# A change to a kernel

A Trainium2 kernel in raw Bass. Each change is traced through the code before it is run; then its result is given, and at the end why.

## The inputs

From the reference program:

~~~python
kernel_name = 'mk_xattn_ffn_d4_seqx_r4_a3c9ac'
~~~

The reference program's inputs, by name, type and shape:

~~~text
x: float32 [1, 2048, 256]
ctx_768: float32 [1, 1601, 192]
mask_BxS2_bf1: bool [1, 1601]
L0_xattn_Wq: float32 [256, 256]
L0_xattn_bq: float32 [256]
L0_xattn_Wkv: float32 [512, 192]
L0_xattn_bkv: float32 [512]
L0_xattn_Wo: float32 [256, 256]
L0_xattn_bo: float32 [256]
L0_ffn_gate_weight: float32 [16, 256]
L0_ffn_expert_up: float32 [16, 256, 128]
L0_ffn_expert_down: float32 [16, 128, 256]
L0_ffn_shared_up: float32 [256, 512]
L0_ffn_shared_down: float32 [512, 256]
L1_xattn_wq: float32 [256, 256]
L1_xattn_bq: float32 [256]
L1_xattn_wk: float32 [192, 256]
L1_xattn_bk: float32 [256]
L1_xattn_wv: float32 [192, 256]
L1_xattn_bv: float32 [256]
L1_xattn_wo: float32 [256, 256]
L1_xattn_bo: float32 [256]
L1_ffn_router_w: float32 [8, 256]
L1_ffn_w1: float32 [8, 1024, 256]
L1_ffn_b1: float32 [8, 1024]
L1_ffn_w2: float32 [8, 256, 1024]
L1_ffn_b2: float32 [8, 256]
L2_xattn_Wq: float32 [256, 256]
L2_xattn_bq: float32 [256]
L2_xattn_Wk: float32 [256, 192]
L2_xattn_bk: float32 [256]
L2_xattn_Wv: float32 [256, 192]
L2_xattn_bv: float32 [256]
L2_xattn_Wo: float32 [256, 256]
L2_xattn_bo: float32 [256]
L2_ffn_Wg: float32 [256, 8]
L2_ffn_bg: float32 [8]
L2_ffn_We: float32 [8, 256, 256]
L2_ffn_be: float32 [8, 256]
L3_xattn_Wq: float32 [256, 256]
L3_xattn_Wk: float32 [192, 256]
L3_xattn_Wv: float32 [192, 256]
L3_xattn_Wo: float32 [256, 256]
L3_ffn_router_w: float32 [256, 16]
L3_ffn_router_b: float32 [16]
L3_ffn_w_gate: float32 [16, 256, 352]
L3_ffn_w_up: float32 [16, 256, 352]
L3_ffn_w_down: float32 [16, 352, 256]
L3_ffn_sw_gate: float32 [256, 352]
L3_ffn_sw_up: float32 [256, 352]
L3_ffn_sw_down: float32 [352, 256]
~~~

## The kernel

This version passes the check below. Parts that the changes do not touch are left out, as marked.

~~~python
import concourse.bass as bass
from concourse import mybir
from contextlib import ExitStack
T, D, S, DC = 2048, 256, 1601, 192
P = 128
NT = T // P
Q = 512
NQ = T // Q
TPQ = Q // P
NK = (S + P - 1) // P
KREM = S - (NK - 1) * P
NG = 4
CK = [401, 400, 400, 400]
CKO = [0, 401, 801, 1201]
MASKED = -float(2.0 ** 127)
CAP = 320
CT = (CAP + P - 1) // P
# ... lines 18 to 23 left out
ATT = [dict(dh=16, pw=32, hpg=4, nsub=1), dict(dh=16, pw=32, hpg=4, nsub=1),
       dict(dh=32, pw=64, hpg=2, nsub=2), dict(dh=16, pw=32, hpg=4, nsub=1)]
FFN = [dict(E=16, EA=20, ft=[128], gated=False, topk=4),
# ... lines 27 to 32 stand in the diff
    def loop(self, it, first, per):
        self.it, self.first, self.per, self.start = it, first, per, self.n
    def end(self, trips):
        assert self.n - self.start == self.per, (self.sem, self.n - self.start, self.per)
        self.n, self.it = self.start + trips * self.per, None
    def step(self, more=1):
        self.n += more
    def at(self, back=0):
        v = self.n - back
        assert v > 0, self.sem
# ... lines 43 to 55 stand in the diff
    slots = [jobs[cut[k]:cut[k + 1]] for k in range(NK)]
    if first and g < NG - 1:
        d = g + 1
        slots[1] = [("turn_x", d, half) for half in range(2)] + slots[1]
        slots[3] = [("query", d, 0)] + slots[3]
        slots[4] = [("query", d, 1)] + slots[4]
    if not (first and g == 0):
        slots[2].append(("den", (g - 1) % NG))
        slots[5].append(("spread", (g - 1) % NG))
        if g == 0:
# ... lines 66 to 73 stand in the diff
def projection_order(L, part):
    keys, values = [("key", u) for u in range(8)], [("value", v) for v in range(NK)]
    if L == 0:
        return keys[0:4] if part == 0 else [x for pair in zip(keys[4:8], values[0:4]) for x in pair] + values[4:]
    if L == 2:
        return keys if part == 0 else values
    return [x for pair in zip(keys, values[0:8]) for x in pair] + values[8:] if part == 0 else []
class Staging:
    def __init__(self, counts, landed):
        self.counts, self.landed = counts, landed
        self.last, self.n = [None, None], 0
    def take(self, kind):
        buf, before = self.n % 2, self.last[self.n % 2]
# ... lines 87 to 89 left out
        self.last[buf] = (self.counts[kind].sem, self.counts[kind].n,
                          self.landed[kind][buf].sem, self.landed[kind][buf].n)
        return buf, before
def build(nc, A, out):
# ... lines 94 to 96 left out
    q_parts = nc.dram_tensor("q_parts", [3, D, T], bf16, kind="Internal").ap()
    k_parts = nc.dram_tensor("k_parts", [3, D, S], bf16, kind="Internal").ap()
    x_place = nc.dram_tensor("x_place", [PLACES, D], f32, kind="Internal").ap()
    y_place = nc.dram_tensor("y_place", [PLACES, D], f32, kind="Internal").ap()
    m_parts = nc.dram_tensor("m_parts", [4, NG * TPQ * P], bf16, kind="Internal").ap()
    ctx = ExitStack()
    with ctx:
        def sb(name, shape, dt=f32, stack=ctx):
            return stack.enter_context(nc.sbuf_tensor(name, shape, dt))
        def sem(name):
            return ctx.enter_context(nc.semaphore(name))
# ... lines 108 to 119 left out
        ones_row = const_rows[0:1, :].rearrange("p (a b) -> p a b", a=4)
        zero_row, mask_row = const_rows[32:33, 0:S], const_rows[64:65, 0:S]
# ... lines 122 to 140 left out
        with first:
            mask_row_u8 = sb("mask_row_u8", [1, S], u8, first)
        att = ExitStack()
        with att:
            PR = [sb(f"probs{i}", [P, 2, Q], f32, att) for i in range(4)]
            OS = [sb(f"o_sum{i}", [P, Q], f32, att) for i in range(2)]
# ... lines 147 to 155 stand in the diff
            MR = sb("m_rest", [16, P], f32, att)
            MP = sb("m_part", [16, 4, P], bf16, att)
            QK = [sb(f"qk{i}", [P, Q], f32, att) for i in range(2)]
            QP = [sb(f"qk_part{i}", [P, 3, Q], bf16, att) for i in range(2)]
            XNC = sb("xn_chunk", [P, TPQ, D], f32, att)
# ... lines 161 to 167 stand in the diff
        small, dense, routing, all_l1 = ExitStack(), ExitStack(), ExitStack(), ExitStack()
        def routing_buffers(tag, stack):
            b = dict(zip("prob sel masked rank within".split(),
                         [sb(f"{n}_{tag}", [P, NT, 16], f32, stack) for n in "prob sel masked rank within".split()]))
            if tag == "s":
                b["t4"] = [sb(f"t4_{tag}_{i}", [P, NT, 4], f32, stack) for i in range(6)]
# ... lines 174 to 176 left out
        with tab:
# ... lines 178 to 200 left out
            with dense:
# ... lines 202 to 208 left out
                YG = [sb(f"y_token{i}", [P, D], f32, dense) for i in range(4)]
# ... lines 210 to 227 left out
        PS = ctx.enter_context(nc.psum_tensor("ps", [P, 8, 512], f32))
# ... lines 229 to 253 left out
        s_vm = sem("s_vm")
        s_vj = sem("s_vj")
# ... lines 256 to 261 stand in the diff
        s_sc = sem("s_sc")
        s_pr = sem("s_pr")
# ... lines 264 to 306 left out
        def fence(eng, n):
            n[0] += 1
            eng.drain().then_inc(s_fence, 1)
# ... lines 310 to 315 stand in the diff
            wpad = Count(s_wpad)
            kp, qp = Count(s_kp), Count(s_qp)
            kd, qd = [Count(s) for s in s_kd], [Count(s) for s in s_qd]
            staged = Staging({"key": Count(s_kp), "query": Count(s_qp)},
                             {"key": [Count(s) for s in s_kd], "query": [Count(s) for s in s_qd]})
# ... lines 321 to 323 left out
            def load_attention_weights(L):
                a = ATT[L]
                dh, pw, hpg = a["dh"], a["pw"], a["hpg"]
# ... lines 327 to 333 left out
                for dst, src in keys:
                    sp.dma_start(dst, src).then_inc(s_wk, 16)
                loads = [(WQ[:], A[f"wq{L}"].rearrange("(k p) n -> p k n", p=P)),
                         (WV0[:], A[f"wv{L}"][0:P, :]), (WV1[0:DC - P, :], A[f"wv{L}"][P:DC, :])]
                for j in range(hpg):
                    loads.append((WO[pw * j:pw * j + dh, :, :],
                                  A[f"wo{L}"].rearrange("(g j d) n -> j d g n", g=NG, j=hpg)[j]))
                if L < 3:
                    loads += [(BQ[:], A[f"bq{L}"].rearrange("(m p) -> p m", p=P)),
                              (WV1[DC - P:DC - P + 1, :], A[f"bv{L}"].rearrange("(a n) -> a n", a=1)),
                              (WO[dh:dh + 1, 0, :], A[f"bo{L}"].rearrange("(a n) -> a n", a=1))]
                for dst, src in loads:
# ... lines 346 to 357 stand in the diff
                sp.wait_ge(s_kp, kp.at())
                m, c = u // 4, u % 4
                n = min(Q, S - c * Q)
                dst = k_parts[:, m * P:(m + 1) * P, c * Q:c * Q + n].rearrange("r p t -> p r t")
                sp.dma_start(dst, QP[buf][:, :, 0:n]).then_inc(s_kd[buf], 16)
                kd[buf].step(16)
            def store_query_parts(c, m):
                buf, _ = staged.take("query")
                qp.step()
                sp.wait_ge(s_qp, qp.at())
                dst = q_parts[:, m * P:(m + 1) * P, c * Q:(c + 1) * Q].rearrange("r p t -> p r t")
                sp.dma_start(dst, QP[buf][:]).then_inc(s_qd[buf], 16)
                qd[buf].step(16)
            def wait_landed(counts):
# ... lines 372 to 401 stand in the diff
                mp.step()
                sp.wait_ge(s_mp, mp.at())
                m_dst = m_parts[:, 0:units * P].rearrange("r (u x) -> u r x", u=units)
                sp.dma_start(m_dst, MP[0:units, :, :]).then_inc(s_md, 16)
                md.step(16)
# ... lines 407 to 413 stand in the diff
            sp.dma_start(C1[0:DC - P, :], A["ctx_t"][P:DC, :]).then_inc(s_ctx, 16)
            load_attention_weights(0)
            for c in range(1, NQ):
                sp.dma_start(X[:, c * TPQ:(c + 1) * TPQ, :], x_chunks[c]).then_inc(s_in, 16)
            sp.dma_start(mask_u8[:, 0:NK - 1], A["mask"][:, 0:P * (NK - 1)].rearrange("a (k p) -> p (a k)", p=P),
                         allow_slow_non_contiguous=True).then_inc(s_mask, 16)
            sp.dma_start(mask_u8[0:KREM, NK - 1:NK], A["mask"][:, P * (NK - 1):S].rearrange("a p -> p a"),
# ... lines 421 to 428 left out
            fence(sp, fences)
            load_constant_rows(0)
# ... lines 431 to 438 stand in the diff
                wait_landed(qd)
                load_queries(L, (0, 0), 0)
# ... lines 441 to 443 left out
                load_queries(L, (0, 2), 2)
                if L == 0:
# ... lines 446 to 453 stand in the diff
                    for g in range(NG):
                        if not (first and g == 0):
# ... lines 456 to 490 left out
                def load_expert(e, par):
                    def at(name):
                        return A[name][bass.ds(e, 1)].rearrange("a p x -> (a p) x")
# ... lines 494 to 499 left out
                    full = sum(1 for r in f["ft"] if r == P)
                    sp.dma_start(wd[par][:, 0:full, :].rearrange("p f n -> p (f n)"), at(f"down{L}")).then_inc(s_w[par], 16)
# ... lines 502 to 515 stand in the diff
                        load_expert(par, par)
                    next_keys()
                    with sp.Fori(1, items // 2) as i:
# ... lines 519 to 525 left out
                elif L == 1:
# ... lines 527 to 546 left out
                    with sp.Fori(0, TILES // 2 - 1) as i:
                        loops = ((yc, 2), (tr, 2))
# ... lines 549 to 553 left out
                        for c, per in loops:
                            c.end(TILES // 2 - 1)
                    for j in range(TILES - 3, TILES):
                        store_tile(j, j % 2)
                    tr.step(2)
                    wf.step(TILES)
# ... lines 560 to 566 stand in the diff
                    px.step(2 * NT * 16)
                    sp.wait_ge(s_px, px.at())
                    def load_rows(e, par):
                        rows = x_place.rearrange("(e r) d -> e r d", r=CAP)[bass.ds(e, 1)].rearrange("a r d -> (a r) d")
                        full = (CT - 1) * P
                        sp.dma_start(XE[par][:, 0:CT - 1, :], rows[0:full, :].rearrange("(t p) d -> p t d", p=P))\
                          .then_inc(s_xe[par], 16)
                        sp.dma_start(XE[par][0:CLAST, CT - 1, :], rows[full:CAP, :]).then_inc(s_xe[par], 16)
                    def store_answers(e, par):
                        rows = y_place.rearrange("(e r) d -> e r d", r=CAP)[bass.ds(e, 1)].rearrange("a r d -> (a r) d")
# ... lines 577 to 579 left out
                        sp.dma_start(rows[full:CAP, :], YE[par][0:CLAST, CT - 1, :]).then_inc(s_yd[par], 16)
# ... lines 581 to 589 left out
                    with sp.Fori(1, 8) as i:
                        loops = ((yc, 2 * CT), (tr, 2))
# ... lines 592 to 610 left out
        def _(pool):
# ... lines 612 to 617 left out
            staged = Staging({"key": Count(s_kp), "query": Count(s_qp)},
# ... lines 619 to 628 left out
            def split(qk, qp_, n, done):
                link(pool.tensor_tensor(qk[:, 0:n], qk[:, 0:n], qp_[:, 0, 0:n], ALU.subtract))
                link(pool.tensor_copy(qp_[:, 1, 0:n], qk[:, 0:n]))
                pool.tensor_tensor(qp_[:, 2, 0:n], qk[:, 0:n], qp_[:, 1, 0:n], ALU.subtract).then_inc(done, 1)
# ... lines 633 to 637 left out
            def split_queries():
                buf, before = staged.take("query")
# ... lines 640 to 645 left out
            def clear_values(L):
                link(pool.memset(V[:], 0.0))
                pool.memset(V[:].rearrange("p k (h w) -> p k h w", w=ATT[L]["pw"])
                            [:, :, :, ATT[L]["dh"]:ATT[L]["dh"] + 1], 1.0).then_inc(s_vm, 1)
# ... lines 650 to 667 left out
            for L in range(4):
# ... lines 669 to 695 left out
                if L in (1, 3):
                    pool.dma_start(x_place.rearrange("(a p) d -> p a d", p=P),
                                   zeros[:].unsqueeze(1).to_broadcast([P, PLACES // P, D])).then_inc(s_z, 16)
                if L == 2:
                    clear_values(3)
# ... lines 701 to 706 stand in the diff
                    z.step(16)
                    pool.wait_ge(s_z, z.at())
# ... lines 709 to 751 left out
        def _(act):
# ... lines 753 to 758 left out
            staged = Staging({"key": Count(s_kp), "query": Count(s_qp)},
                             {"key": [Count(s) for s in s_kd], "query": [Count(s) for s in s_qd]})
            vj, vm = Count(s_vj), Count(s_vm)
            sc, pv, o, ot, rd, dv = Count(s_sc), Count(s_pv), Count(s_pv), Count(s_ot), Count(s_rd), Count(s_ot)
# ... lines 763 to 777 left out
            def take(kind):
                buf, before = staged.take(kind)
# ... lines 780 to 783 left out
            def copy_keys(u):
# ... lines 785 to 787 left out
                buf = take("key")
                act.activation(QK[buf][:, 0:n], PS[:, u % 2, 0:n], ACT.Copy)
                act.activation(QP[buf][:, 0, 0:n], PS[:, u % 2, 0:n], ACT.Copy).then_inc(s_kc, 1)
            def copy_values(L, v):
                dh, pw = ATT[L]["dh"], ATT[L]["pw"]
# ... lines 793 to 808 left out
            for L in range(4):
                a = ATT[L]
                dh, pw, hpg, nsub = a["dh"], a["pw"], a["hpg"], a["nsub"]
                npair = hpg // 2
# ... lines 813 to 820 left out
                for m in range(2):
                    qj.step()
                    act.wait_ge(s_qj, qj.at())
                    buf = take("query")
# ... lines 825 to 848 left out
                def copy_sums(g):
                    o.step(NK * npair)
                    act.wait_ge(s_pv, o.at())
                    if ot.n > 1:
                        act.wait_ge(s_ot, ot.at(1))
# ... lines 854 to 896 left out
                if L in (1, 2):
                    for c in range(NQ):
                        ctc.step()
                        act.wait_ge(s_ct, ctc.at())
                        act.activation(combT[:, c * Q:(c + 1) * Q], PS[0:8, c % 2, :], ACT.Copy).then_inc(s_ctc, 1)
# ... lines 902 to 920 left out
                else:
# ... lines 922 to 945 left out
                    if L < 3:
                        loops = ((h, 2 * NQ * len(ft)), (dn, 2 * NT))
# ... lines 948 to 955 left out
                    else:
                        def routed(par):
# ... lines 958 to 960 left out
                            for t, rows in enumerate(ft):
# ... lines 962 to 965 left out
                                act.activation(SG[job[0] % 2][0:rows, 0:CAP],
                                               PS[0:rows, 2 * (job[0] % 2), 0:CAP], ACT.Silu).then_inc(s_sg, 1)
                                job[0] += 1
                        loops = ((h, 2 * len(ft)), (hr, 2 * len(ft)), (tr, 2))
# ... lines 970 to 980 left out
        def _(dve):
# ... lines 982 to 986 left out
            staged = Staging({"key": Count(s_kp), "query": Count(s_qp)},
                             {"key": [Count(s) for s in s_kd], "query": [Count(s) for s in s_qd]})
            sj, md = Count(s_sj), Count(s_md)
            os_ = Count(s_os)
# ... lines 991 to 994 left out
            sf, rx = Count(s_sf), Count(s_rx)
# ... lines 996 to 1035 left out
            def split(qk, parts, n, done):
                link(dve.tensor_tensor(qk[:, 0:n], qk[:, 0:n], parts[:, 0, 0:n], ALU.subtract))
                link(dve.tensor_copy(parts[:, 1, 0:n], qk[:, 0:n]))
                dve.tensor_tensor(parts[:, 2, 0:n], qk[:, 0:n], parts[:, 1, 0:n], ALU.subtract).then_inc(done, 1)
# ... lines 1040 to 1043 left out
            for u in range(4):
                buf, _ = staged.take("key")
# ... lines 1046 to 1052 left out
            for L in range(4):
                a = ATT[L]
                dh, pw, hpg, nsub = a["dh"], a["pw"], a["hpg"], a["nsub"]
                units = hpg * TPQ
                statistics()
                normalize_chunk(0)
                for m in range(2):
                    buf, _ = staged.take("query")
# ... lines 1061 to 1074 left out
                def side(job, it):
                    bank = 5 + njob[0] % 3
# ... lines 1077 to 1083 left out
                    if job[0] == "max":
                        _, g, u, c = job
                        ins = dve.reduce_max(MX4[g % 2][:, u, c:c + 1], PS[:, bank, 0:CK[c]], AX.X)
                        ins.then_inc(s_sf, 1)
                        if u == units - 1 and c == 3:
                            dve.wait_ge(s_sf, sf.at())
                            dve.reduce_max(MX[g % 2][:, 0:units], MX4[g % 2][:, 0:units, :], AX.X).then_inc(s_mx, 1)
                    elif job[0] == "turn":
                        neg, rest = MN[0:units, :], MR[0:units, :]
                        dve.tensor_scalar(neg, PS[0:units, bank, 0:P], -1.0, None, ALU.mult).then_inc(s_sf, 1)
                        dve.wait_ge(s_sf, sf.at())
# ... lines 1095 to 1097 left out
                        dve.tensor_tensor(MP[0:units, 3, :], rest, MP[0:units, 2, :], ALU.subtract).then_inc(s_mp, 1)
                    elif job[0] == "den":
                        g = job[1]
                        if rx.n > 0:
                            dve.wait_ge(s_rx, rx.at(0))
                        rx.step()
                        dve.reciprocal(RD[:, 0:nd], PS[:, bank, 0:nd]).then_inc(s_sf, 1)
                        dve.wait_ge(s_sf, sf.at())
                        dve.sem_inc(s_rd, 1)
                    elif job[0] == "turn_x":
                        _, d, half = job
                        dve.tensor_copy(xnT[:, half, d * Q:(d + 1) * Q], PS[:, bank, :]).then_inc(s_sf, 1)
                    elif job[0] == "query":
                        _, d, m = job
                        buf, before = staged.take("query")
# ... lines 1113 to 1115 left out
                        dve.wait_ge(s_sf, sf.at())
                        dve.sem_inc(s_qe, 1)
                    elif job[0] == "spread":
                        g = job[1]
                        dve.tensor_tensor(OT[:, g, :], OS[g % 2][:], PS[:, bank, :], ALU.mult).then_inc(s_sf, 1)
                        dve.wait_ge(s_sf, sf.at())
                        dve.sem_inc(s_ot, 1)
                    else:
                        t = (it - 1) * TPQ + job[1]
                        x = X[:, bass.ds(t, 1), :].rearrange("p a d -> p (a d)") if not isinstance(t, int) else X[:, t, :]
                        dve.tensor_tensor(x, x, PS[:, bank, 0:D], ALU.add).then_inc(s_sf, 1)
# ... lines 1127 to 1131 left out
                def iteration(it, first, last):
                    njob[0] = 0
                    for g in range(NG):
                        if first and g < NG - 1:
                            normalize_chunk(g + 1)
                        for k, slot in enumerate(side_schedule(g, hpg, first, last)):
                            sides(slot, it)
                            if last and g == NG - 1 and k < NT - TPQ:
                                if k == 0:
                                    dve.wait_ge(s_sf, sf.at())
# ... lines 1142 to 1144 left out
                with dve.Fori(1, NQ - 1) as it:
                    loops = ((sj, per), (sf, per), (md, 64), (v, 4 * 3), (rx, NG))
# ... lines 1147 to 1154 left out
                dve.wait_ge(s_sf, sf.at())
# ... lines 1156 to 1175 left out
                def rank(z, out_, n):
# ... lines 1177 to 1184 left out
                    for d in range(1, n):
                        now = c
                        if d < n - 1:
                            c, _ = later_greater(d + 1)
# ... lines 1189 to 1304 left out
                def fetched(L):
                    buf = YG1 if L == 1 else [q[:] for q in YG]
# ... lines 1307 to 1334 left out
                def expert(e, last=False):
                    for c in range(NQ + 1):
                        if c < NQ and f["gated"]:
                            for t, rows in enumerate(ft):
# ... lines 1339 to 1348 left out
                                dve.tensor_tensor(HT[c % 2][0:rows, t, :], SG[p][0:rows, :],
                                                  PS[0:rows, 2 * p + 1, :], ALU.mult).then_inc(s_hr, 1)
# ... lines 1351 to 1373 left out
                elif L == 1:
                    def copy_hidden():
                        for half in range(2):
                            up.step()
                            dve.wait_ge(s_up, up.at())
                            dve.tensor_copy(HA[:, half * 512:(half + 1) * 512], PS[:, half, :]).then_inc(s_uc, 1)
# ... lines 1380 to 1397 left out
                    with dve.Fori(1, TILES // 2 - 1) as i:
                        loops = [(up, 4), (y, 2), (yd[0], 16), (yd[1], 16), (tr, 2)]
# ... lines 1400 to 1416 left out
                else:
                    EA = f["EA"]
                    if L < 3:
                        with dve.Fori(0, EA // 2 - 1) as i:
                            loops = [(y, 2 * NT), (yf, 2 * NT)]
# ... lines 1422 to 1431 left out
                    else:
# ... lines 1433 to 1442 left out
                        def products(par):
                            for t, rows in enumerate(ft):
# ... lines 1445 to 1450 left out
                                dve.tensor_tensor(HT[par][0:rows, t, 0:CAP], SG[p][0:rows, 0:CAP],
                                                  PS[0:rows, 2 * p + 1, 0:CAP], ALU.mult).then_inc(s_hr, 1)
# ... lines 1453 to 1455 left out
                        with dve.Fori(1, 8) as i:
                            loops = [(y, 2 * CT), (sg, 2 * len(ft)), (h, 2 * len(ft)), (yd[0], 32), (yd[1], 32)]
# ... lines 1458 to 1462 left out
                            for c, p in loops:
                                c.end(7)
# ... lines 1465 to 1468 left out
        def _(pe):
            fences = [0]
# ... lines 1471 to 1477 stand in the diff
            xe, te, yc = [Count(q) for q in s_xe], Count(s_te), Count(s_yc)
            uc, ge = Count(s_uc), Count(s_ge)
            fence(pe, fences)
            def turn_chunk(bank, tile):
# ... lines 1482 to 1500 left out
            def project_key(u, fresh):
# ... lines 1502 to 1506 left out
                o, cols = PS[:, u % 2, 0:n], slice(m * P, (m + 1) * P)
                mm(o, WK0[:, cols], C0[:, c * Q:c * Q + n], start=True, stop=False)
                mm(o, WK1[:, cols], C1[:, c * Q:c * Q + n], start=False, stop=True).then_inc(s_kj, 1)
            def project_value(v, fresh):
# ... lines 1511 to 1518 left out
                mm(o, C1[:, ks_], WV1[:], start=False, stop=True).then_inc(s_vj, 1)
            def project_next(L, part):
                if part == 0:
                    wk.step(16 * (3 if L < 3 else 2))
                    hpg = ATT[L]["hpg"]
# ... lines 1524 to 1530 left out
            for L in range(4):
                a = ATT[L]
                dh, pw, hpg, nsub = a["dh"], a["pw"], a["hpg"], a["nsub"]
                npair, units = hpg // 2, hpg * TPQ
# ... lines 1535 to 1538 left out
                def project_query(bank, c, m):
                    cols = slice(m * P, (m + 1) * P)
                    mm(PS[:, bank, :], WQ[:, 0, cols], xnT[:, 0, c * Q:(c + 1) * Q], start=True, stop=False)
                    return mm(PS[:, bank, :], WQ[:, 1, cols], xnT[:, 1, c * Q:(c + 1) * Q], start=False, stop=True)
                pe.wait_ge(s_wa, wa.at())
                pe.wait_ge(s_xtc, xtc.at())
                for m in range(2):
# ... lines 1546 to 1558 stand in the diff
                def side(job):
                    bank = 5 + njob[0] % 3
                    fresh = njob[0] < 3
                    njob[0] += 1
                    if job[0] == "max":
                        _, g, u, c = job
                        if u == 0 and c == 0:
                            pe.wait_ge(s_ql[g], ql[g].at())
                            pe.wait_ge(s_ks[g], ks[g].at())
                    elif job[0] == "turn_x" and job[2] == 0:
                        xn.step()
                        pe.wait_ge(s_xn, xn.at())
                    elif job[0] == "query" and job[2] == 0:
                        pe.wait_ge(s_sf, turned[0])
                    elif job[0] == "turn":
                        mx.step()
                        pe.wait_ge(s_mx, mx.at())
                    elif job[0] == "den":
                        os_.step()
                        pe.wait_ge(s_os, os_.at())
                    elif job[0] == "spread":
                        rx.step()
                        pe.wait_ge(s_rx, rx.at())
                    elif job[0] == "out" and job[1] == 0:
                        if ot.n > 0:
                            pe.wait_ge(s_ot, ot.at())
                    if njob[0] == 1:
                        if sf.n > 0:
                            pe.wait_ge(s_sf, sf.at(0))
                    elif not fresh:
                        if sf.n > 2:
                            pe.wait_ge(s_sf, sf.at(2))
                    sf.step()
# ... lines 1592 to 1603 stand in the diff
                        for i in range(TPQ):
                            last = mm(PS[:, bank, i * hpg:(i + 1) * hpg], OS[job[1] % 2][:, i * P:(i + 1) * P],
                                      sel[:, 0:hpg], start=True, stop=True)
                    elif job[0] == "spread":
                        for i in range(TPQ):
                            last = pe.transpose(PS[:, bank, i * P:(i + 1) * P], RDX[:, i * P:(i + 1) * P], ident[:])
                        ot.step()
                    elif job[0] == "turn_x":
                        half = job[2]
# ... lines 1613 to 1623 left out
                def scores(g, k, j, i):
                    r = key_rows(k)
                    b = 2 * (pair[0] % 2)
                    if i == 0:
                        if pr.n > 1:
                            pe.wait_ge(s_pr, pr.at(1))
# ... lines 1630 to 1636 stand in the diff
                        pair[0] += 1
                        last.then_inc(s_sc, 1)
                def weigh(g, k):
                    r = key_rows(k)
                    for j in range(npair):
                        use.step()
                        pe.wait_ge(s_pr, use.at())
                        for i in range(2):
                            jj = 2 * j + i
# ... lines 1646 to 1662 left out
                    pe.wait_ge(s_vc, vc.at())
                def iteration(first, last):
# ... lines 1665 to 1682 stand in the diff
                                if k == 1 and not (first and g == 0):
                                    cs.step()
                                    pe.wait_ge(s_os, cs.at())
                                weigh(g, k - 1)
# ... lines 1687 to 1694 stand in the diff
                    for c, p in loops:
                        c.end(NQ - 2)
                iteration(False, True)
                weigh(NG - 1, NK - 1)
# ... lines 1699 to 1733 left out
                if L in (1, 2):
# ... lines 1735 to 1742 left out
                    for t in range(NT):
# ... lines 1744 to 1746 left out
                        mm(PS[:, 4 + t % 4, 0:D], combT[:, t * P:(t + 1) * P], B2[:], start=True, stop=True).then_inc(s_by, 1)
# ... lines 1748 to 1788 left out
                if L == 2:
                    pe.wait_ge(s_yf, yf.at())
                    with pe.Fori(0, 2) as i:
                        loops = [(yf, 64), (w[0], 16), (w[1], 16)]
# ... lines 1793 to 1807 left out
                elif L == 1:
# ... lines 1809 to 1816 left out
                    def project(e, par, ahead=1):
                        pe.wait_ge(s_te, te.at(ahead))
# ... lines 1819 to 1854 left out
                    with pe.Fori(1, TILES // 2) as i:
                        loops = [(xe[0], 16), (xe[1], 16), (te, 2), (uc, 4), (ge, 2)]
# ... lines 1857 to 1878 left out
                else:
                    EA = f["EA"]
                    nw = {0: 32, 3: 48}[L]
                    if L < 3:
                        with pe.Fori(0, EA // 2) as i:
                            loops = [(hr, 2 * NQ * len(ft)), (yf, 2 * NT), (w[0], nw), (w[1], nw)]
# ... lines 1885 to 1890 left out
                    else:
# ... lines 1892 to 1939 left out
                        with pe.Fori(1, 8) as i:
                            loops = [(hr, 2 * len(ft)), (w[0], nw), (w[1], nw), (xe[0], 32), (xe[1], 32),
# ... lines 1942 to 2003 left out
~~~

## The check

Each version is built for the chip and then run in the instruction-level simulator with its race detector on. The run must end, and the outputs must be finite and agree with the reference within bounds. A version can fail by a data race, a semaphore race, a deadlock, NaN or inf, wrong values, a read of memory that it has not written, or a refusal by the build. The simulator fills memory that was never written with NaN and refuses most reads of bytes that still belong to an earlier tile.

## Change 1, to the kernel above

~~~diff
--- before.py
+++ after.py
@@ -27,6 +27,10 @@
        dict(E=8, EA=8, ft=[128] * 8, gated=False, topk=2),
        dict(E=8, EA=8, ft=[], gated=False, topk=2),
        dict(E=16, EA=17, ft=[128, 128, 96], gated=True, topk=2)]
+ROWS = ([(0, 0, 0), (16, 1, 0), (32, 0, 1), (52, 2, 0), (68, 1, 1), (84, 0, 2)],
+        [(64, 0, 0), (80, 1, 0), (96, 0, 1), (0, 2, 0), (16, 1, 1), (32, 0, 2), (48, 2, 1)])
+MROW, MAX_ROWS, ALL_ROWS = (48, 112), ((0, 49), (64, 113)), (100, 116)
+NROWS = len(ROWS[0]) + len(ROWS[1])
 class Count:
     def __init__(self, sem, n=0):
         self.sem, self.n, self.it, self.per, self.first = sem, n, None, 0, 0
@@ -43,13 +47,19 @@
         return v if self.it is None or self.per == 0 else (self.it - self.first) * self.per + v
 def chunk_of(n, parts):
     return [n * i // parts for i in range(parts + 1)]
+def max_order(hpg):
+    if hpg == 2:
+        return [(u, c) for u in range(2 * TPQ) for c in range(4)]
+    return [((2 * j + odd) * TPQ + t, c) for j in range(2) for t in range(TPQ) for c in range(4) for odd in range(2)]
+def max_jobs(g, hpg, lo, hi):
+    return [("max", g, u, c) for u, c in max_order(hpg)[4 * lo:4 * hi]]
 def side_schedule(g, hpg, first, last):
     units = hpg * TPQ
     nxt1 = not (last and g == NG - 1)
     nxt2 = not (last and g >= NG - 2)
     half = units * 3 // 8
-    late = [("max", (g + 1) % NG, u, c) for u in range(half, units) for c in range(4)] if nxt1 else []
-    early = [("max", (g + 2) % NG, u, c) for u in range(half) for c in range(4)] if nxt2 else []
+    late = max_jobs((g + 1) % NG, hpg, half, units) if nxt1 else []
+    early = max_jobs((g + 2) % NG, hpg, 0, half) if nxt2 else []
     jobs = late + early[:6] + ([("turn", (g + 1) % NG)] if nxt1 else []) + early[6:]
     spread = NK if nxt2 else NK - 3
     cut = chunk_of(len(jobs), spread) + [len(jobs)] * (NK - spread)
@@ -66,8 +76,13 @@
             for i in range(TPQ):
                 slots[6 + i].append(("out", i))
     return slots
-def max_jobs(g, hpg, lo, hi):
-    return [("max", g, u, c) for u in range(lo, hi) for c in range(4)]
+def places(n, npair):
+    if npair == 1:
+        return [min(n, 1), max(n - 1, 0) // 2, max(n - 1, 0) - max(n - 1, 0) // 2]
+    ahead, end = min(n, 2), min(max(n - 2, 0), 2)
+    rest = n - ahead - end
+    mid = (rest + 2) // 3
+    return [ahead, (rest - mid + 1) // 2, mid, (rest - mid) // 2, end]
 def side_prologue(hpg):
     units = hpg * TPQ
     return max_jobs(0, hpg, 0, units) + [("turn", 0)] + max_jobs(1, hpg, 0, units * 3 // 8)
@@ -147,9 +162,9 @@
             RD = sb("recip", [P, 16], f32, att)
             RDX = sb("recip_wide", [P, Q], f32, att)
             OT = sb("o_t", [P, NG, Q], f32, att)
-            KS = sb("k_stack", [100, 16, S], bf16, att)
+            KS = sb("k_stack", [ALL_ROWS[1], 16, S], bf16, att)
             V = sb("v", [P, NK, 512], f32, att)
-            QS = [sb(f"q_stack{i}", [100, 4, Q], bf16, att) for i in range(4)]
+            QS = [sb(f"q_stack{i}", [ALL_ROWS[1], 4, Q], bf16, att) for i in range(4)]
             MX4 = [sb(f"mx4_{i}", [P, 16, 4], f32, att) for i in range(2)]
             MX = [sb(f"mx{i}", [P, 16], f32, att) for i in range(2)]
             MN = sb("m_neg", [16, P], f32, att)
@@ -161,7 +176,7 @@
         ln2 = ExitStack()
         with ln2:
             sb("skip_sums", [P, 4 * 2 * Q + 2 * Q + 16 + Q + NG * Q], f32, ln2)
-            sb("skip_keys", [100, 16, S], bf16, ln2)
+            sb("skip_keys", [ALL_ROWS[1], 16, S], bf16, ln2)
             sb("skip_values", [P, NK, 512], f32, ln2)
             XN = sb("xn", [P, NT, D], f32, ln2)
         tab, rows_tab = ExitStack(), ExitStack()
@@ -256,6 +271,7 @@
         s_vc = sem("s_vc")
         s_ksc = sem("s_ksc")
         s_ks = [sem(f"s_ks{g}") for g in range(NG)]
+        s_kt = [sem(f"s_kt{g}") for g in range(NG)]
         s_ql = [sem(f"s_ql{i}") for i in range(4)]
         s_md = sem("s_md")
         s_mr = sem("s_mr")
@@ -310,6 +326,19 @@
             eng.wait_ge(s_fence, 5 * n[0])
         def key_rows(k):
             return P if k < NK - 1 else KREM
+        def load_keys(eng, L, g):
+            dh, nsub, hpg = ATT[L]["dh"], ATT[L]["nsub"], ATT[L]["hpg"]
+            done = s_kt[g] if L in (1, 3) else s_ks[g]
+            heads = k_parts.rearrange("r (h d) s -> r d h s", d=dh)[:, :, g * hpg:(g + 1) * hpg, :]
+            if nsub == 1:
+                for odd in range(2):
+                    for row, part, _ in ROWS[odd]:
+                        eng.dma_start(KS[row:row + dh, 4 * g + odd:4 * g + 4:2, :], heads[part][:, odd::2, :])\
+                           .then_inc(done, 16)
+            else:
+                for i, (_, part, _) in enumerate(ROWS[0]):
+                    sub, r = i // 3, i % 3 * dh
+                    eng.dma_start(KS[r:r + dh, 4 * g + sub:4 * g + 4:2, :], heads[part]).then_inc(done, 16)
         @block.sync
         def _(sp):
             fences = [0]
@@ -346,12 +375,15 @@
                     sp.dma_start(dst, src, allow_slow_non_contiguous=True).then_inc(s_wa, 16)
             def load_constant_rows(L):
                 ones_flat = const_rows[0:1, 0:S]
-                rows = [(96, mask_row if L == 3 else zero_row)]
-                if L in (0, 2):
-                    rows += [(97, ones_flat), (98, ones_flat), (99, ones_flat)]
-                for row, src in rows:
-                    sp.dma_start(KS[row:row + 1, :, :], src.unsqueeze(1).to_broadcast([1, 16, S]))\
-                      .then_inc(s_ksc, 16)
+                rows = [mask_row if L == 3 else zero_row] + [ones_flat] * 3
+                for i, src in enumerate(rows):
+                    if ATT[L]["nsub"] == 1:
+                        for odd in range(2):
+                            sp.dma_start(KS[MROW[odd] + i:MROW[odd] + i + 1, odd::2, :],
+                                         src.unsqueeze(1).to_broadcast([1, 8, S])).then_inc(s_ksc, 16)
+                    else:
+                        sp.dma_start(KS[96 + i:97 + i, 0::2, :], src.unsqueeze(1).to_broadcast([1, 8, S]))\
+                          .then_inc(s_ksc, 16)
             def store_key_parts(u):
                 buf, _ = staged.take("key")
                 kp.step()
@@ -372,30 +404,26 @@
                 for c in counts:
                     if c.n > 0:
                         sp.wait_ge(c.sem, c.at())
-            def load_keys(L, g):
-                dh, nsub, hpg = ATT[L]["dh"], ATT[L]["nsub"], ATT[L]["hpg"]
-                for row in range(6):
-                    part = [0, 1, 2, 0, 1, 0][row]
-                    src = k_parts[part].rearrange("(h d) s -> d h s", d=dh)[:, g * hpg:(g + 1) * hpg, :]
-                    r, sub = (row, 0) if nsub == 1 else (row % 3, row // 3)
-                    sp.dma_start(KS[r * dh:(r + 1) * dh, 4 * g + sub:4 * g + 4:nsub, :], src)\
-                      .then_inc(s_ks[g], 16)
             def load_queries(L, t, buf):
                 a = ATT[L]
                 dh, hpg = a["dh"], a["hpg"]
                 c, g = (t, 0) if isinstance(t, int) else t
                 cols = bass.ts(c, Q)
                 dst = QS[buf]
+                def heads(part):
+                    return q_parts[part].rearrange("(h d) t -> d h t", d=dh)[:, g * hpg:(g + 1) * hpg, cols]
                 if a["nsub"] == 1:
-                    for row, part in enumerate([0, 0, 0, 1, 1, 2]):
-                        src = q_parts[part].rearrange("(h d) t -> d h t", d=dh)[:, g * hpg:(g + 1) * hpg, cols]
-                        sp.dma_start(dst[row * dh:(row + 1) * dh, :, :], src).then_inc(s_ql[buf], 16)
+                    for odd in range(2):
+                        for row, _, part in ROWS[odd]:
+                            sp.dma_start(dst[row:row + dh, odd::2, :], heads(part)[:, odd::2, :])\
+                              .then_inc(s_ql[buf], 16)
+                        sp.dma_start(dst[MROW[odd]:MROW[odd] + 1, odd::2, :], ones_row[:, 0:2, :])\
+                          .then_inc(s_ql[buf], 16)
                 else:
-                    for row, part in enumerate([0, 0, 0, 1, 1, 2]):
-                        src = q_parts[part].rearrange("(h d) t -> d h t", d=dh)[:, g * hpg:(g + 1) * hpg, cols]
-                        r = row % 3
-                        sp.dma_start(dst[r * dh:(r + 1) * dh, row // 3::2, :], src).then_inc(s_ql[buf], 16)
-                sp.dma_start(dst[96:97, :, :], ones_row).then_inc(s_ql[buf], 16)
+                    for i, (_, _, part) in enumerate(ROWS[0]):
+                        r = i % 3 * dh
+                        sp.dma_start(dst[r:r + dh, i // 3::2, :], heads(part)).then_inc(s_ql[buf], 16)
+                    sp.dma_start(dst[96:97, 0::2, :], ones_row[:, 0:2, :]).then_inc(s_ql[buf], 16)
             def store_max_rows(L, g):
                 a = ATT[L]
                 units = a["hpg"] * TPQ
@@ -407,7 +435,11 @@
                 if md.n > 0:
                     sp.wait_ge(s_md, md.at())
                 src = m_parts[:, 0:units * P].rearrange("r (j x) -> r j x", x=Q)
-                sp.dma_start(QS[g][96:100, 0:4:a["nsub"], :], src).then_inc(s_mr, 16)
+                if a["nsub"] == 1:
+                    for odd in range(2):
+                        sp.dma_start(QS[g][MROW[odd]:MROW[odd] + 4, odd::2, :], src[:, odd::2, :]).then_inc(s_mr, 16)
+                else:
+                    sp.dma_start(QS[g][96:100, 0::2, :], src).then_inc(s_mr, 16)
             x_chunks = A["x"].rearrange("(c t p) d -> c p t d", t=TPQ, p=P)
             sp.dma_start(X[:, 0:TPQ, :], x_chunks[0]).then_inc(s_x0, 16)
             sp.dma_start(C0[:], A["ctx_t"][0:P, :]).then_inc(s_ctx, 16)
@@ -431,8 +463,8 @@
             for u in range(4):
                 store_key_parts(u)
             wait_landed(kd)
-            load_keys(0, 0)
-            load_keys(0, 1)
+            load_keys(sp, 0, 0)
+            load_keys(sp, 0, 1)
             for L in range(4):
                 a = ATT[L]
                 store_query_parts(0, 0)
@@ -446,8 +478,8 @@
                     for u in range(4, 8):
                         store_key_parts(u)
                     wait_landed(kd)
-                    load_keys(0, 2)
-                    load_keys(0, 3)
+                    load_keys(sp, 0, 2)
+                    load_keys(sp, 0, 3)
                 store_max_rows(L, 0)
                 pairs = NK * a["hpg"] // 2
                 def iteration(it, first, last):
@@ -502,14 +534,10 @@
                     if f["gated"]:
                         sp.dma_start(WD[par][0:96, 2, :], at("down3b")).then_inc(s_w[par], 16)
                 def next_keys():
-                    if L in (0, 2):
-                        load_constant_rows(L + 1)
+                    if L == 2:
+                        load_constant_rows(3)
                     for u in range(8):
                         store_key_parts(u)
-                        if L != 1 and u % 4 == 3:
-                            wait_landed(kd)
-                            load_keys(L + 1, u // 2 - 1)
-                            load_keys(L + 1, u // 2)
                 items = f["EA"] if L != 2 else 4
                 if L in (0, 2):
                     for par in range(2):
@@ -560,7 +588,7 @@
                     wait_landed(kd)
                     load_constant_rows(2)
                     for g in range(NG):
-                        load_keys(2, g)
+                        load_keys(sp, 2, g)
                 else:
                     load_expert(16, 0)
                     load_expert(0, 1)
@@ -701,6 +729,11 @@
                 if L < 3:
                     for u in range(8):
                         split_keys(u, staged.take("key")[0])
+                if L in (0, 2):
+                    for c in staged.landed["key"]:
+                        pool.wait_ge(c.sem, c.at())
+                    for g in range(NG):
+                        load_keys(pool, L + 1, g)
                 if L == 0:
                     yf.step(FFN[0]["EA"] * NT)
                 if L in (1, 3):
@@ -1471,7 +1504,8 @@
             mm = pe.matmul
             xn, xtc, wa, wk = Count(s_xn), Count(s_xtc), Count(s_wa), Count(s_wk)
             kc, vc, qc = Count(s_kc), Count(s_vc), Count(s_qc)
-            ksc, ks, ql, mr = Count(s_ksc), [Count(s) for s in s_ks], [Count(s) for s in s_ql], Count(s_mr)
+            ksc, ql, mr = Count(s_ksc), [Count(s) for s in s_ql], Count(s_mr)
+            ks_queues = [[Count(s) for s in s_ks], [Count(s) for s in s_kt]]
             pr, use, cs, rx, os_, ot, sf, mx = Count(s_pr), Count(s_pr), Count(s_os), Count(s_rx), Count(s_os), Count(s_ot), Count(s_sf), Count(s_mx)
             gl, cb, ctc, yf = Count(s_gl), Count(s_cb), Count(s_ctc), Count(s_yf, YF_FREE)
             w, hr = [Count(s) for s in s_w], Count(s_hr, HR_FREE)
@@ -1546,13 +1580,16 @@
                     qc.step()
                     project_query(7 if m == 0 else 4, 0, m).then_inc(s_qj, 1)
                 pe.wait_ge(s_qc, qc.at())
-                ksc.step({0: 4 * 16, 1: 16, 2: 4 * 16, 3: 16}[L])
+                nks, nql = (NROWS * 16, (NROWS + 2) * 16) if nsub == 1 else (6 * 16, 7 * 16)
+                nmr = 32 // nsub
+                ksc.step({0: 8 * 16, 1: 0, 2: 4 * 16, 3: 8 * 16}[L])
                 pe.wait_ge(s_ksc, ksc.at())
                 for g in range(NG):
-                    ks[g].step(6 * 16)
+                    ks_queues[L % 2][g].step(nks)
                 for q in range(3):
-                    ql[q].step(7 * 16)
+                    ql[q].step(nql)
                 njob, pair, used, turned = [0], [0], [0], [0]
+                ks = ks_queues[L % 2]
                 sel = sel16 if dh == 16 else sel32
                 def slot_of(j):
                     return j * nsub
@@ -1592,12 +1629,9 @@
                     if job[0] == "max":
                         _, g, u, c = job
                         j, qt = u // TPQ, u % TPQ
-                        for sub in range(nsub):
-                            rows = 97 if sub == 0 else 96
-                            s = slot_of(j) + sub
-                            ks0 = (g * hpg + j) * nsub + sub
-                            last = mm(PS[:, bank, 0:CK[c]], QS[g][0:rows, s, qt * P:(qt + 1) * P],
-                                      KS[0:rows, ks0, CKO[c]:CKO[c] + CK[c]], start=sub == 0, stop=sub == nsub - 1)
+                        lo, hi = MAX_ROWS[j % 2] if nsub == 1 else (0, 97)
+                        last = mm(PS[:, bank, 0:CK[c]], QS[g][lo:hi, slot_of(j), qt * P:(qt + 1) * P],
+                                  KS[lo:hi, (g * hpg + j) * nsub, CKO[c]:CKO[c] + CK[c]], start=True, stop=True)
                     elif job[0] == "turn":
                         last = pe.transpose(PS[0:units, bank, 0:P], MX[job[1] % 2][:, 0:units], ident[:])
                     elif job[0] == "den":
@@ -1630,7 +1664,7 @@
                         pr.step()
                     jj = 2 * j + i
                     for sub in range(nsub):
-                        rows = 100 if sub == 0 else 96
+                        rows = ALL_ROWS[jj % 2] if nsub == 1 else (100, 96)[sub]
                         last = mm(PS[0:r, b + i, :], KS[0:rows, (g * hpg + jj) * nsub + sub, k * P:k * P + r],
                                   QS[g][0:rows, slot_of(jj) + sub, :], start=sub == 0, stop=sub == nsub - 1)
                     if i == 1:
@@ -1665,18 +1699,19 @@
                     njob[0] = 0
                     for g in range(NG):
                         if not (last and g > 0):
-                            ql[(g + 3) % 4].step(7 * 16)
-                        mr.step(16)
+                            ql[(g + 3) % 4].step(nql)
+                        mr.step(nmr)
                         pe.wait_ge(s_mr, mr.at())
                         for k, slot in enumerate(side_schedule(g, hpg, first, last)):
-                            for job in slot[:2]:
-                                side(job)
-                            cut = [2 + n for n in chunk_of(max(len(slot) - 2, 0), 2 * npair)]
+                            jobs = list(slot)
+                            share = places(len(slot), npair)
                             for j in range(npair):
                                 for i in range(2):
+                                    for _ in range(share[2 * j + i]):
+                                        side(jobs.pop(0))
                                     scores(g, k, j, i)
-                                    for job in slot[cut[2 * j + i]:cut[2 * j + i + 1]]:
-                                        side(job)
+                            for job in jobs:
+                                side(job)
                             if k == 0 and not (first and g == 0):
                                 weigh((g - 1) % NG, NK - 1)
                             elif k > 0:
@@ -1687,8 +1722,8 @@
                 njobs = sum(len(s) for g in range(NG) for s in side_schedule(g, hpg, False, False))
                 iteration(True, False)
                 with pe.Fori(1, NQ - 1) as it:
-                    loops = [(mr, 64), (pr, NG * NK * npair), (use, NG * NK * npair), (cs, NG), (os_, NG), (ot, NG), (rx, NG),
-                             (sf, njobs), (mx, NG)] + [(c, 7 * 16) for c in ql]
+                    loops = [(mr, NG * nmr), (pr, NG * NK * npair), (use, NG * NK * npair), (cs, NG), (os_, NG), (ot, NG), (rx, NG),
+                             (sf, njobs), (mx, NG)] + [(c, nql) for c in ql]
                     for c, p in loops:
                         c.loop(it, 1, p)
                     iteration(False, False)
~~~

### Trace

1. The hunks, in order.
- `ROWS`, `MROW`, `MAX_ROWS`, `ALL_ROWS`, `NROWS`: a new partition layout for `KS` and `QS`, even and odd heads apart.
- `max_order`, `max_jobs`, `side_schedule`: the order of the max jobs.
- `places`: how many side jobs PE puts before each score.
- `KS`, `QS`, `skip_keys`: 100 partitions become 116.
- `s_kt[g]`: four new semaphores.
- Shared `load_keys(eng, L, g)`; sp's own copy goes.
- `load_constant_rows`, `load_queries`, `store_max_rows`: rows, slots and counts on `s_ksc`, `s_ql`, `s_mr`.
- `next_keys`: loses key loads, waits and constant rows for layer 1. Pool waits on `s_kd` and loads keys for L+1 in (1, 3).
- PE: `nks`, `nql`, `nmr`, `ks_queues`; one matmul per max job; `ALL_ROWS` in scores; `share`; loop periods.

2. Row coverage, dh=16. Even heads: rows 0-15, 16-31, 32-47, then `MROW[0]`=48 to 51, then 52-67, 68-83, 84-99. All of 0..99 is covered once. Odd heads: 64-79, 80-95, 96-111, mask rows 112-115, then 0-15, 16-31, 32-47, 48-63. All of 0..115 is covered. Does each product pair the same parts on both sides? `load_keys` takes the second member and `load_queries` the third, at the same row. Even pairs are k0q0, k1q0, k0q1, k2q0, k1q1, k0q2, the old set. Odd adds k2q1, a legitimate smaller term. No duplicate product exists.

3. Slots. For nsub=1, `KS[..., 4 * g + odd:4 * g + 4:2, :]` names two slots and `heads[part][:, odd::2, :]` two heads, [16, 2, 1601] on each side. Head j lies in slot 4g+j, and PE reads `(g * hpg + jj)`. For nsub=2, i=0..5 gives sub=i//3 and r=0, 32, 64; slots 4g+sub and 4g+sub+2 match `(g * hpg + jj) * nsub + sub` with hpg=2. Queries use `i // 3::2`, the same. All shapes agree.

4. Max operands. nsub=1: rows 0:49 for even j, 64:113 for odd j. Each holds k0q0, k1q0, k0q1 and the mask row. nsub=2: 0:97 of sub 0, the same three products. Is dropping the small products wrong? The result is only the subtracted shift, which enters numerator and denominator alike; the score keeps all its products. The missing terms are of third-part size, so exp stays near 1 at its top. Values hold.
Start partition 64 is a legal row tile start by the Trainium skill's tensor engine page, and 49 rows stay inside 64..127. Both operands start at `lo`.

5. Even and odd jobs now use different row tiles and may run together. The Trainium skill's PSUM page warns against two row tiles writing one bank at once. Banks are `5 + njob[0] % 3`, so adjacent jobs differ, and job n+3 waits `sf.at(2)`, which is DVE's completion on job n. Job 1 of an iteration waits `sf.at(0)`, covering the wrap. Score banks are 0-3. No shared bank is open.

6. Order of max jobs. For hpg=4 the list has 2·4·4·2=64 entries. The first is u=0, c=0, so the `ql`/`ks` waits `if u == 0 and c == 0` still precede every read of the group. The last is j=3, t=3, c=3: u=15, which is DVE's `u == units - 1 and c == 3`. half=6 slices 24 early and 40 late, the old counts. For hpg=2 the order is the old one, 12 and 20. DVE and PE share the function, so they agree.

7. Does `places` use every job? n=16, npair=2: ahead 2, end 2, rest 12, mid 4, giving [2, 4, 4, 4, 2]; four are used and the last 2 drain in `for job in jobs`. n=3: [2, 0, 0, 0, 1]. n=0: zeros. npair=1, n=5: [1, 2, 2]. Totals are right and job order is unchanged.
Could an earlier job deadlock? No slot of this kernel holds more than 7 jobs, and at those sizes no job moves ahead of a score. Those added at the tail (`den`, `spread`) remain after the scores when n≥3, and with n≤2, npair=2 they stood ahead before as well. `den` in slot 2 waits `s_os`, which `cs` already met at k=1. `turn` waits on `s_mx`, which DVE raises from earlier max jobs alone. No cycle is visible.

8. Counts. Keys: 6+7=13 DMAs, `nks`=208; layer 2: 6, 96. Queries: 13 plus two ones rows, 15·16=240=`nql`; layer 2: 7·16. Max rows: two DMAs, `32 // 1`=32; layer 2: 16. Loop periods use `NG * nmr` and `nql`. Constants: layer 0 8 DMAs (128), layer 1 none, layer 2 four (192 total), layer 3 eight (320). PE steps 8·16, 0, 4·16, 8·16: 128, 128, 192, 320. They agree.
Two `s_mr` DMAs share one wait, but it asks for their full sum. Can group g+1 add early? Its store needs `turn` g+1, which PE issues after its wait for g. No.

9. Layer 1 gets no constant rows. Are they intact? Layer 0 wrote even 48-51 and odd 112-115. The layer 1 key load touches even 0-47 and 52-99, odd 0-111. Zero mask and ones survive, and the old code also kept rows 97-99 from layer 0. Layer 2 rewrites rows 96-99 of even slots and all 0-95. Layer 3 replaces 48-51 and 112-115 through `load_constant_rows(3)`. Its placement is that of the old row 96 write, which the scores also read. In QS, row 48/112 is written by the ones DMA before a max reads it, and 49-51/113-115 by `store_max_rows` before the `mr` wait opens scores.

10. Pool's loads. RAW on `k_parts`: sp stores with `.then_inc(s_kd[buf], 16)`; Pool waits `c.at()` for both buffers after its eight `take("key")`. The lines stepping `landed` are left out, but `self.last` records those same counts as the landing target. Full counts mean landed data.
WAR on `KS`: PE projects the next keys after its attention matmuls, `s_kj` leads to ACT, Pool, sp and `s_kd`; Pool thus starts after the scores. WAR on `k_parts` at layer 2: PE has waited on `s_kt[g]` for all four groups before projecting those keys. Closed.
Deadlock? sp's removed `wait_landed(kd)` only frees it; it stores u=7 after `s_kp`, which Pool raised before waiting.

11. Semaphore ownership: sp alone increments `s_ks`, Pool alone `s_kt`. PE's values: `s_ks` 208 then 304, `s_kt` 208 then 416. Layer 3 loads start after layer 1's wait. `ks = ks_queues[L % 2]` is set before `side` is defined. The Pool DMA is bf16 to bf16 with 3202-byte runs, 32 per DMA, legal on its queue. Reads of queries keep their order, since `load_queries` sits where it did.

12. Space: bytes per partition are unchanged, since only partition counts grow, to 116. Four semaphores are added; the total in use cannot be formed from the printed lines.

13. The riskiest new access is Pool's write of `KS` for layers 1 and 3; `pool.wait_ge(c.sem, c.at())` closes it together with the projection chain. Residual risk lies in left-out lines: the step inside `take` and the semaphore total. No fault was found, so the forecast is a pass.

Verdict before the run: it passes the check (chance of passing: 83 in 100).

### Result

The version deadlocked.

~~~text
DeadlockException: Deadlock detected!
simulate(): machine quiescent with 21 timeline(s) still parked — deadlock:
  core 0 I-1554: parked on SemWait { wait: SyncWait { sync_type: semaphore, id: 155, ant_name: Some("s_mp"), wait_mode: sem_ge_imm, wait_value: Some(49), wait_reg: None }, receive_overhead_ns: 0 }
  core 0 I-16919: parked on SemWait { wait: SyncWait { sync_type: semaphore, id: 152, ant_name: Some("s_sj"), wait_mode: sem_ge_imm, wait_value: Some(2789), wait_reg: None }, receive_overhead_ns: 7 }
  core 0 I-3006: parked on SemWait { wait: SyncWait { sync_type: semaphore, id: 122, ant_name: Some("s_qe"), wait_mode: sem_ge_imm, wait_value: Some(19), wait_reg: None }, receive_overhead_ns: 35 }
[cut]
~~~

## Trying a fix

The message is cut. The printed part has `s_mp` wanted at 49, `s_sj` at 2789 and `s_qe` at 19. Three layers give 48 turns, 1100 + 1100 + 588 = 2788 side jobs and 18 `query` jobs, so all three wait for layer 3's first ones: PE never issued its first `max`. Its wait names `s_ks[g]` but takes the value from `ks[g]`, which `ks = ks_queues[L % 2]` turns into the `s_kt` count at odd layers. Layer 3 wants 208 + 208 = 416, while `s_ks[g]` ends at 208 + 96 = 304. In layer 1 the same line wants 208, already reached in layer 0, so it does not guard Pool's loads. The repair can take semaphore and value from one `Count`. Renaming the semaphore at PE's wait mends both layers and keeps Pool's loads.

~~~diff
--- before.py
+++ after.py
@@ -1602,5 +1602,5 @@
                         if u == 0 and c == 0:
                             pe.wait_ge(s_ql[g], ql[g].at())
-                            pe.wait_ge(s_ks[g], ks[g].at())
+                            pe.wait_ge(ks[g].sem, ks[g].at())
                     elif job[0] == "turn_x" and job[2] == 0:
                         xn.step()
~~~

Even layers wait for `s_ks[g]` at 208 and 304, odd layers for `s_kt[g]` at 208 and 416, and 13 or 6 DMAs supply exactly these. Layer 1's wait now also orders Pool's loads before the scores and before the next projection. No count or space changes. The remaining risk is a race or wrong value in layer 3 that the deadlock hid, likely around Pool's wait on the landed counts or the reuse of `KS`; the arithmetic printed favours a pass. Chance of passing: 80 in 100.

The patched version passed the check.

The run confirms that the patched wait ends the stop at layer 3 and that the outputs agree; the patched version was not run on a chip. The patch cures the fault: semaphore and value now come from one `Count`, and Pool's loads and every other part of the change stay. PE's own parked wait is not in the printed part of the message; the counts point to it, and the patch, which changes that line alone, bears it out. The totals of 1100 and 588 side jobs include each layer's last `den`, `spread` and `out` jobs, which likely stand in left-out lines.

## Why change 1 failed

The rule is that a `wait_ge` passes only when the semaphore it names reaches the value, whichever counter supplied that value. It comes from the code and from the deadlock message.

Before the change, `ks[g]` was always the `Count` of `s_ks[g]`, and sp's key loads raised that semaphore in all four layers, so the wait's two arguments agreed.

A chip would hang likewise, as the Trainium skill's hang page lists unsatisfiable waits.

The trace in hindsight. Step 11 failed. It computed 304 for `s_ks` and 416 for `s_kt`, and noted that `ks` is rebound, but never put those numbers into `pe.wait_ge(s_ks[g], ks[g].at())`. It assumed that the wait's semaphore followed the counter. That line stands in `side`, outside the hunks of the diff.

Step 10 is false where it says PE "has waited on `s_kt[g]` for all four groups": no printed PE line of the failing version waits on `s_kt`. Its closure of the layer 2 `k_parts` reuse therefore lacked its support, and Pool's layer 1 loads into `KS` had no PE wait on their completion in the printed lines. Step 11's "Layer 3 loads start after layer 1's wait" lacks its support for the same reason. Step 13's "closes it" claims too much: Pool's wait and the projection chain order its loads after the stores and the earlier scores, but not PE's later reads after the loads. The failing run went through layer 1, and the printed part of its message names no race.

Step 6 leaned on the same wait as guarding every read, and step 7's "No cycle is visible" missed a stop that needs no cycle.

To carry over. When a change splits one semaphore's increments over two and selects the counter by layer, check at every wait that the semaphore and the counter are the same pair, and put each layer's total into the unchanged wait lines.
